# A change to a kernel

A Trainium2 kernel in raw Bass. Each change is traced through the code before it is run; then its result is given, and at the end why.

## The inputs

From the reference program:

~~~python
kernel_name = 'mk_decoder_preln_d1_seqx_r8_90e990'
~~~

The reference program's inputs, by name, type and shape:

~~~text
x: float32 [1, 1024, 128]
ctx_1024: float32 [1, 6404, 128]
L0_attn_down_w: float32 [128, 64]
L0_attn_down_b: float32 [64]
L0_attn_up_w: float32 [64, 128]
L0_attn_up_b: float32 [128]
L0_attn_norm1_w: float32 [64]
L0_attn_norm2_w: float32 [128]
L0_attn_qkv1_w: float32 [32, 96]
L0_attn_qkv1_b: float32 [96]
L0_attn_proj1_w: float32 [32, 32]
L0_attn_proj1_b: float32 [32]
L0_attn_rpb1: float32 [19, 8]
L0_attn_qkv2_w: float32 [32, 96]
L0_attn_qkv2_b: float32 [96]
L0_attn_proj2_w: float32 [32, 32]
L0_attn_proj2_b: float32 [32]
L0_attn_rpb2: float32 [39, 8]
L0_attn_ffn_w1: float32 [128, 256]
L0_attn_ffn_b1: float32 [256]
L0_attn_ffn_w2: float32 [256, 128]
L0_attn_ffn_b2: float32 [128]
L0_xattn_Wq: float32 [128, 128]
L0_ffn_router_w: float32 [128, 8]
L0_ffn_router_b: float32 [8]
L0_ffn_sw1: float32 [128, 256]
L0_ffn_sb1: float32 [256]
L0_ffn_sw2: float32 [256, 128]
L0_ffn_sb2: float32 [128]
L0_ffn_rw1: float32 [8, 128, 256]
L0_ffn_rb1: float32 [8, 256]
L0_ffn_rw2: float32 [8, 256, 128]
L0_ffn_rb2: float32 [8, 128]
~~~

## The kernel

This version passes the check below. Parts that the changes do not touch are left out, as marked.

~~~python
from contextlib import ExitStack
import concourse.bass as bass
from concourse import mybir
F32 = mybir.dt.float32
F32R = mybir.dt.float32r
BF16 = mybir.dt.bfloat16
ALU = mybir.AluOpType
ACT = mybir.ActivationFunctionType
AX = mybir.AxisListType
P = 128
T = 1024
D = 128
NT = T // P
HALVES = 2
TH = NT // HALVES
CH = T // HALVES
DI = 64
C = DI // 2
HD = 4
HID = 256
NC = HID // P
E = 8
EX = E + 1
ROWS = 3 * EX
QKV = 3 * C
# ... lines 26 to 34 stand in the diff
for _b in BRANCHES:
    _b["shift"] = _b["w"] // 2
    _b["slots"] = P // _b["groups"]
    _b["nh"] = 8 // _b["groups"]
    _b["cols"] = 3 * HD * _b["nh"]
    _b["chunks"] = -(-_b["w"] // 4)
    _b["first"] = (_b["shift"], _b["shift"] - _b["windows"][0] * _b["w"])
FRONT = -(-max(_b["windows"][0] * _b["w"] - _b["shift"] for _b in BRANCHES) // P)
# ... lines 43 to 49 stand in the diff
V_N2, V_B1, V_UPB, V_PB, V_N1, V_EB1 = 0, 1, 3, 4, 5, 7
NV = V_EB1 + EX * NC
R_DB, R_B2, R_RB = 0, DI, DI + D
NR = R_RB + E
# ... lines 54 to 63 left out
def spread(ap, axis, n):
    ap = ap.unsqueeze(axis)
    shape = list(ap.shape)
    shape[axis] = n
    return ap.broadcast_to(shape)
def decoder_layer(nc, x, x_cols, ctx, first, consts, proj_up, up_w, qkv_w, bias, late, moe_w1, moe_w2,
                  moe_b2, out):
    with ExitStack() as stack:
        def sb(name, shape, dt=F32):
            return stack.enter_context(nc.sbuf_tensor(name, shape, dt))
        def sem(name):
            return stack.enter_context(nc.semaphore(name))
# ... lines 76 to 79 left out
        down_sb, ident = first_sb[:, 0:DI + P], first_sb[:, DI + P:DI + 2 * P]
# ... lines 81 to 97 left out
        elems = [b["w"] * b["nh"] * b["w"] for b in BRANCHES]
# ... lines 99 to 101 left out
        minus_half = sb("minus_half", [P, NT])
# ... lines 103 to 108 stand in the diff
        xn = sb("xn", [P, NT, D])
        xs = sb("xs", [P, NT, D])
        ss = sb("ss", [P, NT])
        rstd1 = sb("rstd1", [P, NT])
        half_ident = sb("half_ident", [P, P])
# ... lines 114 to 118 left out
        xp = [sb(f"xp_{h}", [P, TH, D]) for h in range(2)]
        ss2 = [sb(f"ss2_{h}", [P, TH]) for h in range(2)]
        rstd2 = [sb(f"rstd2_{h}", [P, TH]) for h in range(2)]
        ffn_hids = sb("ffn_hids", [P, 2, NC, CH])
# ... lines 123 to 135 stand in the diff
        pr = sb("pr", [P, 2, T])
        prT = sb("prT", [P, 2, T])
# ... lines 138 to 144 stand in the diff
        lmx = [sb(f"lmx_{h}", [P, TH]) for h in range(2)]
        lsum = [sb(f"lsum_{h}", [P, TH]) for h in range(2)]
        gt = [sb(f"gt_{h}", [P, TH, E * E]) for h in range(2)]
        eq = [sb(f"eq_{h}", [P, TH, E * E]) for h in range(2)]
        wts = [sb(f"wts_{h}", [P, TH, ROWS]) for h in range(2)]
        wts_hi = [sb(f"wts_hi_{h}", [P, TH, EX], F32R) for h in range(2)]
        wT = sb("wT", [EX, CH])
        w_parts = sb("w_parts", [ROWS, CH], F32R)
        acc = sb("acc", [P, NT, D])
        x2 = [acc[:, h * TH:(h + 1) * TH, :] for h in range(2)]
        xT_sb = acc[:].rearrange("p t d -> p (t d)")
# ... lines 156 to 162 stand in the diff
        with ExitStack() as early:
# ... lines 164 to 186 stand in the diff
            xf_lo[h] = sb(f"xf_lo_{h}", [P, CH], F32R)
        ld_down = sem("ld_down")
# ... lines 189 to 205 left out
        cleared = sem("cleared")
# ... lines 207 to 209 left out
        w1_low_ready = sem("w1_low_ready")
# ... lines 211 to 214 left out
        bias_high = sem("bias_high")
# ... lines 216 to 231 left out
        win_ready = [[sem(f"win{b['w']}_ready_{h}") for h in range(HALVES)] for b in BRANCHES]
# ... lines 233 to 235 left out
        qk_ready = [sem("qk10_ready"), sem("qk20_ready")]
# ... lines 237 to 242 stand in the diff
        vn_ready = [sem("vn10_ready"), sem("vn20_ready")]
# ... lines 244 to 298 left out
        gated = sem("gated")
        high_ready = sem("high_ready")
        low_ready = sem("low_ready")
# ... lines 302 to 307 left out
        def window_sum(b, h):
            if b == 0:
                return ps[:, 4 * h + 1:4 * h + 2, 0:400]
# ... lines 311 to 320 stand in the diff
            return Z_BANKS[h][n % len(Z_BANKS[h])]
        def z_before(q):
            return max([p for p in range(q) if z_bank(p) == z_bank(q)], default=None)
        def hidden_at(q):
            n = q % (DEEP * NC)
            return hid[:, n // NC, n % NC, :]
        def part_at(parts, q):
            return parts[:, q % (DEEP * NC), :]
        def gate(h, e):
# ... lines 330 to 340 stand in the diff
            return 7 if k else bank(h, 3)
# ... lines 342 to 345 left out
        def ffn_at(h, c, k):
            a, z = PIECES[h][k]
            at = 0 if len(PIECES[h]) == 1 else c * (z - a) * P
# ... lines 349 to 384 left out
        def _(sp):
# ... lines 386 to 396 left out
            for h in range(HALVES):
                sp.wait_ge(wT_ready, h + 1)
                sp.dma_start(gate_rows[:, h * CH:(h + 1) * CH], wT[:]).then_inc(gates_stored, 16)
                sp.wait_ge(gates_stored, 16 * (h + 1))
                if h == 0:
                    sp.wait_ge(wv_ps[0], HALVES)
                    sp.wait_ge(wv_ps[1], HALVES)
                else:
# ... lines 405 to 411 stand in the diff
                for t in range(TH):
                    sp.wait_ge(x3_ready, h * TH + t + 1)
                    sp.dma_start(out_v[:, h * TH + t, :], acc[:, h * TH + t, :]).then_inc(stored, 16)
            sp.wait_ge(stored, 16 * NT)
        @block.gpsimd
        def _(pool):
            steps = [0]
            def step(ins):
                steps[0] += 1
                ins.then_inc(pool_step, 1)
            def settle():
                pool.wait_ge(pool_step, steps[0])
            pool.memset(zeros16[:], 0.0).then_inc(zeros_clear, 1)
# ... lines 425 to 430 stand in the diff
                settle()
# ... lines 432 to 494 left out
        def window_part(b, h):
            a, z = BRANCHES[b]["first"]
            cut = BRANCHES[b]["windows"][0] * BRANCHES[b]["w"] - a
            src = ps[0:C, 2 + 2 * b:4 + 2 * b, :].rearrange("p a n -> p (a n)")
# ... lines 499 to 502 left out
        def _(act):
# ... lines 504 to 507 left out
            def downc_copy():
                act.wait_ge(setup_ps, 1)
                act.activation(downc[:], ps[:, 7, 0:DI], ACT.Copy).then_inc(downc_ready, 1)
            def wqc_copy():
                act.wait_ge(wqc_ps, 1)
                act.activation(wqc, ps[:, 7, DI:DI + P], ACT.Copy).then_inc(wqc_ready, 1)
            def half_copy():
                act.wait_ge(ld_down, 16)
# ... lines 516 to 522 stand in the diff
                act.wait_ge(ld_vec, 16)
                dst, src = window_part(b, h)
                act.activation(dst, src, ACT.Copy, scale=cols_sb[0:C, V_N1 + b:V_N1 + b + 1]).then_inc(win_ready[b][h], 1)
            def qkv_copy(b, h):
                br = BRANCHES[b]
                act.wait_ge(qkv_ps[b], h + 1)
                src = ps[:, qkv_bank(b, h), 0:br["w"] * br["cols"]]
                src = src.rearrange("p (i c h) -> p c i h", i=br["w"], c=3 * HD)
# ... lines 531 to 541 left out
            def pu_copy():
                act.wait_ge(setup_ps, 2)
                act.wait_ge(cleared, 2)
                for b in range(2):
                    for g in range(4):
                        r = slice(32 * g, 32 * g + 32)
                        act.activation(pu[b][r, g, :], ps[r, 0, 128 * b:128 + 128 * b], ACT.Copy).then_inc(pu_ready, 1)
                act.activation(out_bias[:], ps[:, 0, 256:257], ACT.Identity,
                               bias=cols_sb[:, V_UPB:V_UPB + 1]).then_inc(out_bias_ready, 1)
            def v_copy():
                act.wait_ge(v_ps, 1)
                act.activation(v_sb[:].rearrange("p (a t) d -> p a (t d)", a=2), ps[:, 6:8, :],
# ... lines 554 to 560 stand in the diff
                act.wait_ge(vn_ready[b], h + 1)
                act.wait_ge(cleared, 4)
# ... lines 563 to 573 left out
            def xc20_copy(h):
# ... lines 575 to 577 left out
                at = MARGIN - br["first"][h]
                for a in range(2):
                    src = ps[:, bank(h, 2 + a), :].rearrange("p (i c s) -> p i c s", i=2, s=br["slots"])
                    src = src[:, :, 0:br["chunks"], 0:n]
                    dst = xcT[:, at:at + n * br["w"]].rearrange("p (s c i) -> p i c s", c=br["chunks"], i=4)
                    act.activation(dst[:, 2 * a:2 * a + 2], src, ACT.Identity,
                                   bias=out_bias[:, 0:1]).then_inc(xc20_ready, 1)
# ... lines 585 to 595 left out
            def ffn_gelu(h, c, k):
                a, z = PIECES[h][k]
                act.wait_ge(ffn_h_ps, ffn_count(h, c, k))
                act.activation(ffn_hid[h][:, c, a * P:z * P], ps[:, ffn_bank(h, c, k), ffn_at(h, c, k)], ACT.Gelu,
# ... lines 600 to 605 stand in the diff
            def softmax(t):
# ... lines 607 to 650 left out
            def b2_high():
                act.wait_ge(ld_b2, 16)
                act.activation(b2_parts[:], moe_b2_sb[:], ACT.Copy).then_inc(b2_high_ready, 1)
            def w2_high():
                act.wait_ge(ld_moe, 16)
                act.wait_ge(qk_ps[0], HALVES)
                act.wait_ge(qk_ps[1], HALVES)
                act.activation(w2_hi[:], moe_w2_sb[:], ACT.Copy).then_inc(w2_high_ready, 1)
            def moe_gelu(h, e, c):
# ... lines 660 to 675 stand in the diff
                    act.wait_ge(moe_ps, q - DEEP * NC + 1)
# ... lines 677 to 683 stand in the diff
            downc_copy()
# ... lines 685 to 706 left out
            xp_squares(0, 0)
# ... lines 708 to 713 stand in the diff
            ffn_gelu(0, 1, 0)
# ... lines 715 to 746 left out
            moe_high(0, 0, 1)
            moe_gelu(0, 2, 0)
            x1T_copy(1, 0)
# ... lines 750 to 782 stand in the diff
            moe_gelu(0, 7, 0)
            xf_high(1, 1)
            moe_gelu(0, 7, 1)
# ... lines 786 to 832 stand in the diff
            y_copy(1, 1, 2)
# ... lines 834 to 836 left out
        def _(dve):
            steps = [0]
            def step(ins):
                steps[0] += 1
                ins.then_inc(dve_step, 1)
            def settle():
                dve.wait_ge(dve_step, steps[0])
# ... lines 844 to 879 left out
            def window_cols20():
                dve.wait_ge(win_clear, 4)
                dve.wait_ge(win_ps[1], 1)
                dst, src = window_part(1, 0)
                dve.tensor_scalar(dst, src, cols_sb[0:C, V_N1 + 1:V_N1 + 2], None, ALU.mult).then_inc(win_ready[1][0], 1)
            def bias_low():
                dve.wait_ge(bias_high, 1)
                low = slice(BIAS_LOW, BIAS_MASK)
                dve.tensor_tensor(bias_parts[low, 0:BIAS_SEL], bias_sb[low, 0:BIAS_SEL],
                                  bias_parts[low, 0:BIAS_SEL].bitcast(F32), ALU.subtract).then_inc(bias_ready, 1)
            def xs_begin():
# ... lines 891 to 893 left out
                dve.tensor_tensor(xs[:], x_sb[:], spread(rows_sb[:, R_B2:R_B2 + D], 1, NT),
                                  ALU.add).then_inc(xs_begun, 1)
            def w1_low(a):
                dve.wait_ge(w1_high_ready, 1)
                n = EX // W1_CUTS
# ... lines 899 to 951 stand in the diff
                dve.wait_ge(wv_ps[b], h + 1)
                values = window_out(b, h).rearrange("p (d r) -> p d r", d=HD + 1)
                step(dve.reciprocal(stat[b][:, 1, :], values[:, HD, :]))
                settle()
# ... lines 956 to 959 left out
            def xc_add(h):
# ... lines 961 to 964 left out
                at = MARGIN - br["first"][h]
                for a in range(2):
                    chunks = br["chunks"] - a
                    src = ps[:, bank(h, a), :].rearrange("p (i c s) -> p i c s", i=2, s=br["slots"])
# ... lines 969 to 973 left out
            def xp_add(h, k):
# ... lines 975 to 978 left out
                src = ps[:, bank(h, 2), a * D:z * D].rearrange("p (t d) -> p t d", t=z - a)
                dve.tensor_tensor(xp[h][:, a:z, :], src, xn[:, hs, :], ALU.add).then_inc(xp_ready, z - a)
            def xp_norm(h, k):
                a, z = PIECES[h][k]
                dve.wait_ge(rstd2_ready, h * TH + z)
                dve.tensor_tensor(sq[h][:, a:z, :], xp[h][:, a:z, :], spread(rstd2[h][:, a:z], 2, D),
                                  ALU.mult).then_inc(h_ready, z - a)
# ... lines 986 to 991 stand in the diff
                                  ALU.add).then_inc(x1_ready, z - a)
                dve.wait_ge(x1_ready, h * TH + z)
                for t in range(a, z):
                    step(dve.bn_stats(st2[h][:, t, :], x1[h][:, t, :]))
# ... lines 996 to 1016 left out
            def x2_tile(t):
# ... lines 1018 to 1022 left out
                dve.scalar_tensor_tensor(x2[h][:, t % TH, :], value_cols(t), rden[:, t:t + 1],
                                         x1[h][:, t % TH, :], ALU.mult, ALU.add).then_inc(x2_ready, 1)
            def x2_moments(t):
                h = t // TH
                dve.wait_ge(x2_ready, t + 1)
                step(dve.bn_stats(st2[h][:, t % TH, :], x2[h][:, t % TH, :]))
                settle()
                dve.bn_aggr(mv3[:, t, :], st2[h][:, t % TH, :]).then_inc(stats3, 1)
# ... lines 1031 to 1036 stand in the diff
            def xf_low(h, n):
# ... lines 1038 to 1040 left out
                dve.tensor_tensor(xf_lo[h][:, a * P:z * P], xfT[h][:, a * P:z * P],
                                  xf_hi[h][:, a * P:z * P].bitcast(F32), ALU.subtract).then_inc(xf_low_ready, 1)
# ... lines 1043 to 1050 left out
            def router(h):
# ... lines 1052 to 1074 left out
                dve.tensor_tensor(wts[h][:, :, 2 * EX:ROWS], wts[h][:, :, 0:EX],
                                  wts_hi[h][:].bitcast(F32), ALU.subtract).then_inc(wts_ready, 1)
            def b2_low():
                low = slice(0, EX)
                dve.wait_ge(b2_high_ready, 1)
                dve.tensor_tensor(b2_parts[low, :], moe_b2_sb[low, :], b2_parts[low, :].bitcast(F32),
# ... lines 1081 to 1102 stand in the diff
                dve.wait_ge(y_tok_ps, h * TH + z)
                for t in range(a, z):
                    g = h * TH + t
                    dve.tensor_tensor(acc[:, g, :], ps[:, Y_BANKS[h][t], t * D:(t + 1) * D], acc[:, g, :],
                                      ALU.add).then_inc(x3_ready, 1)
# ... lines 1108 to 1114 left out
            xi_norm(1)
# ... lines 1116 to 1182 stand in the diff
            pT_copy(2)
# ... lines 1184 to 1201 left out
            moe_low(0, 0, 0)
            w2_low(0)
            w2_low(1)
            x1_moments(1, 0)
# ... lines 1206 to 1299 stand in the diff
            x3_tiles(1, 0, 1)
# ... lines 1301 to 1304 left out
        def _(pe):
            def mm(dst, lhs, rhs, start=True, stop=True):
                return pe.matmul(dst, lhs, rhs, start=start, stop=stop)
# ... lines 1308 to 1377 left out
            def proj_up():
# ... lines 1379 to 1383 left out
                mm(ps[:, 0, 256:257], upb_sb[:], cols_sb[0:DI, V_PB:V_PB + 1]).then_inc(setup_ps, 1)
            def qk_sum(b, h, n):
                banks = window_sum(b, h)
                if n == 0:
                    pe.wait_ge(qkv_act[b], h + 1)
                    if b == 1 and h == 0:
                        pe.wait_ge(win_ready[0][1], 1)
# ... lines 1391 to 1421 stand in the diff
                if part == parts - 1:
                    last.then_inc(wv_ps[b], 1)
            def v_rows():
                pe.wait_ge(g_ready, 1)
                for t in range(NT):
                    last = pe.transpose(ps[:, 6 + t // 4, (t % 4) * P:(t % 4 + 1) * P], kT[:, t * P:(t + 1) * P], ident)
                last.then_inc(v_ps, 1)
            def out_columns(b, h):
# ... lines 1430 to 1435 left out
                for c in range(br["chunks"]):
                    last = mm(ps[:, bank(h, 1 - b), c * s:(c + 1) * s],
# ... lines 1438 to 1570 left out
            def hidden(h, e, c):
# ... lines 1572 to 1586 left out
                mm(z, w1_hi[:, e, cols], xf_lo[h][:], start=False).then_inc(moe_h_ps, 1)
            def output(h, e, c):
                q = (h * EX + e) * NC + c
                if q == 0:
                    pe.wait_ge(xfT_ready, 2)
                    pe.wait_ge(w2_low_ready, W1_CUTS)
# ... lines 1593 to 1602 stand in the diff
                pe.wait_ge(y_ready, h * TH + z)
# ... lines 1604 to 1612 left out
                for t in range(a, z):
                    last = pe.transpose(ps[:, Y_BANKS[h][t], t * P:(t + 1) * P], x1T[h][:, t * P:(t + 1) * P], ident)
# ... lines 1615 to 1837 left out
def kernel(**inputs):
# ... lines 1839 to 1847 left out
    def grouped(n, groups):
        w = np.concatenate([attn(f"qkv{n}_w"), attn(f"qkv{n}_b")[None]], 0)
        return w.reshape(C + 1, 3, groups, -1, HD).transpose(0, 2, 1, 4, 3).reshape(C + 1, QKV)
# ... lines 1851 to 1857 stand in the diff
        apart = (i[:, None] < br["shift"]) != (i[None, :] < br["shift"])
# ... lines 1859 to 1866 stand in the diff
    cols[:, V_UPB] = attn("up_b")
    cols[:DI, V_PB] = np.concatenate([attn("proj1_b"), attn("proj2_b")])
    cols[:C, V_N1:V_N1 + 2] = attn("norm1_w").reshape(2, C).T
    b1 = np.concatenate([moe("sb1")[None], moe("rb1")], 0)
# ... lines 1871 to 1878 left out
    arrays = {
# ... lines 1880 to 1883 left out
        "consts": np.concatenate([np.tile(rows, (P, 1)), cols], 1),
        "proj_up": np.stack([np.stack([np.tile(attn(f"proj{n}_w").T, (1, 4)) for n in (1, 2)], 1),
# ... lines 1886 to 1902 left out
~~~

## The check

Each version is built for the chip and then run in the instruction-level simulator with its race detector on. The run must end, and the outputs must be finite and agree with the reference within bounds. A version can fail by a data race, a semaphore race, a deadlock, NaN or inf, wrong values, a read of memory that it has not written, or a refusal by the build. The simulator fills memory that was never written with NaN and refuses most reads of bytes that still belong to an earlier tile. The race detector takes semaphore waits and drains, with what follows from them, as order. Queue order serves between TensorE's matmuls and transposes, except in the row-tile case below; on another engine it does not order a compute instruction's write after an earlier compute instruction's read, whatever the distance. It also counts as data races, when nothing orders them, two engines on one PSUM bank and 32-partition quadrant, reads included; two matmuls from different row tiles of one tiling mode into one bank and quadrant; and two Pool instructions in which different Q7 cores both read or both write the same 16 partitions, the cores being counted from each operand's start partition. A wait on an engine's compute instruction covers its earlier compute instructions. Most reads of SBUF or PSUM bytes last written under another tensor's name are refused, padding included.

## Change 1, to the kernel above

~~~diff
--- before.py
+++ after.py
@@ -26,9 +26,7 @@
 DEEP = 3
 Z_BANKS = ((0, 1), (0, 1, 4, 5))
 Y_BANKS = ((6, 6, 6, 6), (2, 6, 7, 4))
-PAIRED = ((0, 0), (1, 0), (0, 1), (1, 1))
-HALVED = ((0, 0), (1, 0), (0, 1), (1, 1))
-QUARTERED = ()
+SOLO = ((0, 0), (1, 8))
 PIECES = (((0, 2), (2, 4)), ((0, 4),))
 MASKED = -(2.0 ** 100)
 BRANCHES = (dict(w=10, groups=2, windows=(52, 51)), dict(w=20, groups=4, windows=(27, 25)))
@@ -43,7 +41,7 @@
 PARTS = (slice(0, FRONT), slice(FRONT, NT))
 BIAS_AT = (BRANCHES[1]["w"] * BRANCHES[1]["nh"] * BRANCHES[1]["w"], 0)
 BIAS_SEL = BIAS_AT[0] + BRANCHES[0]["w"] * BRANCHES[0]["nh"] * BRANCHES[0]["w"]
-BIAS_COLS = BIAS_SEL + 2 * P
+BIAS_COLS = BIAS_SEL + 2 * HALVES * P
 BIAS_LOW, BIAS_MASK, BIAS_ROWS = 32, 64, 65
 XCOLS = 640
 MARGIN = BRANCHES[1]["shift"]
@@ -103,6 +101,7 @@
         downc = sb("downc", [P, DI])
         pu = [sb(f"pu{b['w']}", [P, 4, D]) for b in BRANCHES]
         out_bias = sb("out_bias", [P, 1])
+        table = sb("table", [P, 1])
         st = sb("st", [P, NT, 6])
         mv = sb("mv", [P, NT, 2])
         rstd0 = sb("rstd0", [P, NT])
@@ -123,13 +122,19 @@
         ffn_hid = [ffn_hids[:, h] for h in range(2)]
         gates_late = ffn_hids[:].rearrange("p a c n -> p (a c) n")
         bias_sb = ffn_hids[0:BIAS_ROWS].rearrange("p a c n -> p (a c n)")[:, 0:BIAS_COLS]
-        hid = sb("hid", [P, DEEP, NC, CH])
-        x1 = [sb(f"x1_{h}", [P, TH, D]) for h in range(2)]
+        room = sb("room", [P, DEEP * NC * CH + 5 * CH])
+        hid = room[:, 0:DEEP * NC * CH].rearrange("p (a c n) -> p a c n", a=DEEP, c=NC)
+        def room_columns(n):
+            at = DEEP * NC * CH + n * CH
+            return room[:, at:at + CH]
+        def room_tokens(n):
+            return room_columns(n).rearrange("p (t d) -> p t d", t=TH)
+        x1 = [sb("x1_0", [P, TH, D]), room_tokens(0)]
         st2 = [sb(f"st2_{h}", [P, TH, 6]) for h in range(2)]
         mv2 = [sb(f"mv2_{h}", [P, TH, 2]) for h in range(2)]
         rstd3 = [sb(f"rstd3_{h}", [P, TH]) for h in range(2)]
-        xl = [sb(f"xl_{h}", [P, TH, D]) for h in range(2)]
-        x1T = [sb(f"x1T_{h}", [P, CH]) for h in range(2)]
+        xl = [room_tokens(1), room_tokens(2)]
+        x1T = [sb("x1T_0", [P, CH]), room_columns(3)]
         kT = sb("kT", [P, T])
         gT = sb("gT", [P, T])
         v_sb = sb("v_sb", [P, NT, D])
@@ -138,7 +143,7 @@
         nmx = sb("nmx", [P, NT])
         den = sb("den", [P, NT])
         rden = sb("rden", [P, NT])
-        xfT = [sb(f"xfT_{h}", [P, CH]) for h in range(2)]
+        xfT = [sb("xfT_0", [P, CH]), room_columns(4)]
         mv3 = sb("mv3", [P, NT, 2])
         rstd4 = sb("rstd4", [P, NT])
         lg = [sb(f"lg_{h}", [P, TH, E]) for h in range(2)]
@@ -156,7 +161,7 @@
         pr_cols = pr[:].rearrange("p a n -> p (a n)")
         ctx_sb = pr_cols[:, 0:T + D]
         ctxT_sb, wqT_sb, wqc = ctx_sb[:, 0:T], ctx_sb[:, T:T + D], pr_cols[:, T + D:T + 2 * D]
-        winT = [hid[0:C + 1].rearrange("p a c n -> p (a c n)")[:, 0:HALVES * XCOLS],
+        winT = [room[0:C + 1, 0:HALVES * XCOLS],
                 prT[0:C + 1].rearrange("p a n -> p (a n)")[:, 0:HALVES * XCOLS]]
         w1_hi = sb("w1_hi", [P, EX, HID], F32R)
         w1_lo = sb("w1_lo", [P, EX, HID], F32R)
@@ -164,23 +169,27 @@
             def under(name, shape, dt=F32):
                 return early.enter_context(nc.sbuf_tensor(name, shape, dt))
             moe_w1_sb = under("moe_w1_sb", [P, EX, HID])
-            prod = [under(f"prod{b['w']}", [P, HD + 1, n]) for b, n in zip(BRANCHES, elems)]
+            prod_first = [under(f"prod{b['w']}", [P, HD + 1, n]) for b, n in zip(BRANCHES, elems)]
             qkv = [[under(f"qkv{b['w']}_{h}", [P, 3 * HD, b["w"], b["nh"]]) for h in range(2)] for b in BRANCHES]
             moe_w2_sb = under("moe_w2_sb", [P, EX, NC, D])
-            bias_parts = under("bias_parts", [BIAS_ROWS, BIAS_COLS], F32R)
+            bias_parts = under("bias_parts", [P, BIAS_COLS], F32R)
             xi = under("xi", [P, NT, DI])
             xi2 = under("xi2", [P, NT, DI])
             hT, sq = [None] * HALVES, [None] * HALVES
             for h in range(HALVES):
                 hT[h] = under(f"hT_{h}", [P, CH])
                 sq[h] = under(f"sq_{h}", [P, TH, D])
-        sc = [prod[b][:, HD, :] for b in range(2)]
+        w1_room = moe_w1_sb[:].rearrange("p e n -> p (e n)")
+        second = [w1_room[:, 0:(HD + 1) * elems[0]],
+                  room[:, HALVES * XCOLS:HALVES * XCOLS + (HD + 1) * elems[1]]]
+        prod = [[prod_first[b], second[b].rearrange("p (d n) -> p d n", d=HD + 1)] for b in range(2)]
+        sc = [[prod[b][h][:, HD, :] for h in range(HALVES)] for b in range(2)]
         w2_lo = sb("w2_lo", [P, EX, NC, D], F32R)
         gates = sb("gates", [P, E, CH])
         high = sb("high", [P, DEEP * NC, CH], F32R)
         low = sb("low", [P, DEEP * NC, CH], F32R)
         w2_hi = sb("w2_hi", [P, EX, NC, D], F32R)
-        sb("between", [P, 160])
+        sb("between", [P, 160 + HALVES * P])
         xf_hi, xf_lo = [None] * HALVES, [None] * HALVES
         for h in range(HALVES):
             xf_hi[h] = sb(f"xf_hi_{h}", [P, CH], F32R)
@@ -237,6 +246,8 @@
         qk_ps = [sem("qk10_ps"), sem("qk20_ps")]
         wv_ready = [sem("wv10_ready"), sem("wv20_ready")]
         va_ready = [sem("va10_ready"), sem("va20_ready")]
+        bias_clear = sem("bias_clear")
+        table_loaded = sem("table_loaded")
         wv_ps = [sem("wv10_ps"), sem("wv20_ps")]
         sc_ready = [sem("sc10_ready"), sem("sc20_ready")]
         exp_ready = [sem("exp10_ready"), sem("exp20_ready")]
@@ -311,10 +322,6 @@
             return ps[:, 4 * h + 2:4 * h + 4, 0:400]
         def window_out(b, h):
             return ps[:, 4 * h + 1 - b, 0:(HD + 1) * BRANCHES[b]["w"] * BRANCHES[b]["nh"]]
-        def qk_parts(b, h):
-            return 2 if (b, h) in PAIRED else HD
-        def qk_count(b, h):
-            return sum(1 if (b, u) in PAIRED else HD for u in range(h))
         W1_CUTS = 3
         def z_bank(q):
             h, n = q // (EX * NC), q % (EX * NC)
@@ -330,11 +337,25 @@
             if h == 0:
                 return gates[:, e - 1, :]
             return gates_late[:, e - 1, :] if e <= E // 2 else gates[:, e - 1 - E // 2, :]
-        def gated_count(h, e):
-            return NC * (h * E + e)
+        def parts(h, e):
+            return ((0, 1), (1, 2)) if (h, e) in SOLO else ((0, NC),)
+        def part_of(h, e, c):
+            return c if (h, e) in SOLO else 0
+        def part_count(h, e, c):
+            before = sum(len(parts(n // EX, n % EX)) for n in range(h * EX + e))
+            return before + part_of(h, e, c) + 1
+        def part_count_at(q):
+            n, c = q // NC, q % NC
+            return part_count(n // EX, n % EX, c)
+        def gated_count(h, e, c):
+            before = sum(len(parts(n // EX, n % EX)) for n in range(h * EX + e) if n % EX)
+            return before + part_of(h, e, c) + 1
+        def hidden_part(h, e, a, z):
+            return hid[:, (h * EX + e) % DEEP, a:z, :]
+        def split_part(split, h, e, a, z):
+            n = (h * EX + e) % DEEP * NC
+            return split[:, n + a:n + z, :]
         XF_PARTS = ((0, 3), (3, 4))
-        def halved(b, h):
-            return (b, h) in HALVED
         def bank(h, n):
             return 4 * h + n
         def columns_bank(h, k):
@@ -405,7 +426,7 @@
                     sp.wait_ge(ffn_ps, NT)
                 for e in range(1, EX):
                     if h and e > E // 2:
-                        sp.wait_ge(gated, gated_count(0, e - E // 2))
+                        sp.wait_ge(gated, gated_count(0, e - E // 2, NC - 1))
                     sp.dma_start(gate(h, e), gate_rows[e:e + 1, h * CH:(h + 1) * CH].broadcast_to([P, CH])).then_inc(ld_gate[h][e - 1], 16)
             out_v = out.rearrange("o (t p) d -> (o p) t d", p=P)
             for h in range(HALVES):
@@ -425,6 +446,9 @@
             step(pool.memset(minus_half[:], -0.5))
             pool.memset(pu[0][:], 0.0).then_inc(cleared, 1)
             pool.memset(pu[1][:], 0.0).then_inc(cleared, 1)
+            pool.wait_ge(cleared, 2)
+            pool.memset(bias_parts[BIAS_MASK:P, :].bitcast(F32), 0.0).then_inc(bias_clear, 1)
+            pool.wait_ge(bias_clear, 1)
             settle()
             def rstd(dst, src, scale, eps, ready, count=1):
                 step(pool.tensor_scalar(dst, src, scale, eps, ALU.mult, ALU.add))
@@ -516,7 +540,8 @@
                 act.activation(half_ident[:], ident, ACT.Copy, scale=0.5).then_inc(half_ready, 1)
             def bias_split():
                 act.wait_ge(ld_bias, 16)
-                act.activation(bias_parts[:], bias_sb, ACT.Copy).then_inc(bias_high, 1)
+                act.wait_ge(bias_clear, 1)
+                act.activation(bias_parts[0:BIAS_ROWS, :], bias_sb, ACT.Copy).then_inc(bias_high, 1)
             def window_cols(b, h):
                 act.wait_ge(win_ps[b], h + 1)
                 act.wait_ge(win_clear, 4)
@@ -554,7 +579,10 @@
                                ACT.Copy).then_inc(v_ready, 1)
             def window_exp(b, h):
                 act.wait_ge(sc_ready[b], h + 1)
-                act.activation(sc[b], sc[b], ACT.Exp).then_inc(exp_ready[b], 1)
+                act.activation(sc[b][h], sc[b][h], ACT.Exp).then_inc(exp_ready[b], 1)
+            def gelu_table():
+                act.wait_ge(ld_down, 16)
+                act.activation(table[:], ident[:, 0:1], ACT.Gelu).then_inc(table_loaded, 1)
             def ox_copy(b, h):
                 br = BRANCHES[b]
                 w, n = br["w"], br["nh"] * HD
@@ -600,6 +628,8 @@
                                bias=cols_sb[:, V_B1 + c:V_B1 + c + 1]).then_inc(ffn_h_ready, z - a)
             def x1T_copy(h, k):
                 a, z = PIECES[h][k]
+                if h:
+                    act.wait_ge(wv_ps[1], HALVES)
                 act.wait_ge(x1T_ps, h * TH + z)
                 act.activation(x1T[h][:, a * P:z * P], ps[:, columns_bank(h, k), a * P:z * P],
                                ACT.Copy).then_inc(x1T_ready, z - a)
@@ -660,16 +690,18 @@
                 q = (h * EX + e) * NC + c
                 act.wait_ge(moe_h_ps, q + 1)
                 if q >= DEEP * NC:
-                    act.wait_ge(low_ready, q - DEEP * NC + 1)
+                    act.wait_ge(low_ready, part_count_at(q - DEEP * NC))
                 else:
                     act.wait_ge(qkv_ps[0], HALVES)
+                    act.wait_ge(wv_ps[1], HALVES)
                 i = V_EB1 + e * NC + c
                 act.activation(hidden_at(q), ps[:, z_bank(q), :], ACT.Gelu,
                                bias=cols_sb[:, i:i + 1]).then_inc(moe_h_ready, 1)
-            def moe_high(h, e, c):
-                q = (h * EX + e) * NC + c
+            def moe_high(h, e, k=0):
+                a, z = parts(h, e)[k]
+                q = (h * EX + e) * NC + z - 1
                 if e:
-                    act.wait_ge(gated, gated_count(h, e - 1) + c + 1)
+                    act.wait_ge(gated, gated_count(h, e, z - 1))
                 else:
                     act.wait_ge(moe_h_ready, q + 1)
                 if q >= DEEP * NC:
@@ -677,7 +709,7 @@
                 else:
                     act.wait_ge(wv_ps[0], HALVES)
                     act.wait_ge(wv_ps[1], HALVES)
-                act.activation(part_at(high, q), hidden_at(q), ACT.Copy).then_inc(high_ready, 1)
+                act.activation(split_part(high, h, e, a, z), hidden_part(h, e, a, z), ACT.Copy).then_inc(high_ready, 1)
             def y_copy(h, a, z):
                 act.wait_ge(moe_ps, (h + 1) * EX * NC)
                 act.activation(x1T[h][:, a * P:z * P], ps[:, 2 + h, a * P:z * P], ACT.Copy).then_inc(y_ready, z - a)
@@ -708,6 +740,7 @@
             b2_high()
             xp_squares(0, 1)
             window_exp(1, 1)
+            gelu_table()
             hT_copy(0, 0)
             hT_copy(0, 1)
             ffn_gelu(0, 0, 0)
@@ -750,33 +783,27 @@
             moe_gelu(0, 2, 1)
             moe_gelu(0, 3, 0)
             softmax(4)
-            moe_high(0, 1, 0)
-            moe_high(0, 1, 1)
+            moe_high(0, 1)
             pT_copy(4)
             softmax(5)
             moe_gelu(0, 3, 1)
             moe_gelu(0, 4, 0)
-            moe_high(0, 2, 0)
             moe_gelu(0, 4, 1)
             pT_copy(5)
             softmax(6)
-            moe_high(0, 2, 1)
+            moe_high(0, 2)
             w_split(0)
-            moe_high(0, 3, 0)
-            moe_high(0, 3, 1)
-            moe_high(0, 4, 0)
+            moe_high(0, 3)
             pT_copy(6)
             softmax(7)
             moe_gelu(0, 5, 0)
             moe_gelu(0, 5, 1)
             pT_copy(7)
-            moe_high(0, 4, 1)
-            moe_high(0, 5, 0)
+            moe_high(0, 4)
             moe_gelu(0, 6, 0)
-            moe_high(0, 5, 1)
+            moe_high(0, 5)
             xf_high(1, 0)
             xfT_copy(1, 0)
-            moe_high(0, 6, 0)
             xfT_copy(1, 1)
             moe_gelu(0, 6, 1)
             router_exp(1)
@@ -786,47 +813,37 @@
             moe_gelu(0, 8, 0)
             moe_gelu(0, 8, 1)
             wT_copy(1)
-            moe_high(0, 6, 1)
-            moe_high(0, 7, 0)
-            moe_high(0, 7, 1)
+            moe_high(0, 6)
+            moe_high(0, 7)
             moe_gelu(1, 0, 0)
             moe_gelu(1, 0, 1)
-            moe_high(0, 8, 0)
-            moe_high(0, 8, 1)
-            moe_high(1, 0, 0)
-            moe_high(1, 0, 1)
+            moe_high(0, 8)
+            moe_high(1, 0)
             moe_gelu(1, 1, 0)
             moe_gelu(1, 1, 1)
             moe_gelu(1, 2, 0)
             moe_gelu(1, 2, 1)
             w_split(1)
             moe_gelu(1, 3, 0)
-            moe_high(1, 1, 0)
-            moe_high(1, 1, 1)
-            moe_high(1, 2, 0)
-            moe_high(1, 2, 1)
-            moe_high(1, 3, 0)
+            moe_high(1, 1)
+            moe_high(1, 2)
             moe_gelu(1, 3, 1)
             moe_gelu(1, 4, 0)
             moe_gelu(1, 4, 1)
             moe_gelu(1, 5, 0)
             moe_gelu(1, 5, 1)
-            moe_high(1, 3, 1)
-            moe_high(1, 4, 0)
+            moe_high(1, 3)
             moe_gelu(1, 6, 0)
             moe_gelu(1, 6, 1)
             moe_gelu(1, 7, 0)
-            moe_high(1, 4, 1)
-            moe_high(1, 5, 0)
-            moe_high(1, 5, 1)
-            moe_high(1, 6, 0)
+            moe_high(1, 4)
+            moe_high(1, 5)
             y_copy(0, 0, 4)
-            moe_high(1, 6, 1)
-            moe_high(1, 7, 0)
+            moe_high(1, 6)
             moe_gelu(1, 7, 1)
             moe_gelu(1, 8, 0)
             moe_gelu(1, 8, 1)
-            moe_high(1, 7, 1)
+            moe_high(1, 7)
             moe_high(1, 8, 0)
             moe_high(1, 8, 1)
             y_copy(1, 0, 1)
@@ -899,53 +916,45 @@
                 e = slice(a * n, (a + 1) * n)
                 dve.tensor_tensor(w1_lo[:, e], moe_w1_sb[:, e], w1_hi[:, e].bitcast(F32),
                                   ALU.subtract).then_inc(w1_low_ready, 1)
-            SHAPE = "p (j i h) -> p j i h"
-            def window_product(b, h, d):
+            SHAPE = "p d (j i h) -> p d j i h"
+            def window_product(b, h):
                 br = BRANCHES[b]
                 w, nh = br["w"], br["nh"]
                 dve.wait_ge(qkv_act[b], h + 1)
-                if h:
-                    dve.wait_ge(wv_ps[b], h)
-                q = qkv[b][h][:, d]
-                k = qkv[b][h][:, HD + d]
-                product = dve.tensor_tensor(prod[b][:, d, :].rearrange(SHAPE, i=w, h=nh),
-                                            spread(q, 1, w), spread(k, 2, w), ALU.mult)
-                if qk_parts(b, h) == HD:
-                    product.then_inc(qk_ready[b], 1)
-                else:
-                    step(product)
+                if (b, h) == (0, 1):
+                    dve.wait_ge(w1_low_ready, W1_CUTS)
+                q = qkv[b][h][:, 0:HD]
+                k = qkv[b][h][:, HD:2 * HD]
+                step(dve.tensor_tensor(prod[b][h][:, 0:HD, :].rearrange(SHAPE, i=w, h=nh),
+                                       spread(q, 2, w), spread(k, 3, w), ALU.mult))
             def window_pairs(b, h):
                 settle()
-                dve.tensor_tensor(prod[b][:, 0:2, :], prod[b][:, 0:2, :], prod[b][:, 2:4, :],
+                dve.tensor_tensor(prod[b][h][:, 0:2, :], prod[b][h][:, 0:2, :], prod[b][h][:, 2:4, :],
                                   ALU.add).then_inc(qk_ready[b], 1)
             def window_scores(b, h):
                 w = BRANCHES[b]["w"]
                 dve.wait_ge(qk_ps[b], h + 1)
                 scores = window_sum(b, h).rearrange("p a (j r) -> p a j r", j=w // (b + 1))
-                rows4 = sc[b].rearrange("p (a j r) -> p a j r", a=b + 1, j=w // (b + 1))
+                rows4 = sc[b][h].rearrange("p (a j r) -> p a j r", a=b + 1, j=w // (b + 1))
                 top = stat[b][:, 0, :]
                 step(dve.tensor_reduce(top, scores.rearrange("p a j r -> p r a j"), AX.XY, ALU.max))
                 settle()
                 dve.tensor_tensor(rows4, scores, spread(spread(top, 1, w // (b + 1)), 1, b + 1),
                                   ALU.subtract).then_inc(sc_ready[b], 1)
-            def window_weighted(b, h, d):
+            def window_weighted(b, h):
                 br = BRANCHES[b]
                 w, nh = br["w"], br["nh"]
-                if d == 0:
-                    dve.wait_ge(exp_ready[b], h + 1)
-                v = qkv[b][h][:, 2 * HD + d]
-                dve.tensor_tensor(prod[b][:, d, :].rearrange(SHAPE, i=w, h=nh), sc[b].rearrange(SHAPE, i=w, h=nh),
-                                  spread(v, 2, w), ALU.mult).then_inc(wv_ready[b], 1)
+                dve.wait_ge(exp_ready[b], h + 1)
+                dve.wait_ge(qk_ps[b], h + 1)
+                v = qkv[b][h][:, 2 * HD:3 * HD]
+                weights = sc[b][h].rearrange("p (j i h) -> p j i h", i=w, h=nh)
+                dve.tensor_tensor(prod[b][h][:, 0:HD, :].rearrange(SHAPE, i=w, h=nh), spread(weights, 1, HD),
+                                  spread(v, 3, w), ALU.mult).then_inc(wv_ready[b], 1)
             def value_add(b, h):
-                dve.wait_ge(wv_ready[b], HD * (h + 1))
+                dve.wait_ge(wv_ready[b], h + 1)
                 n = elems[b] // 2
-                added = dve.tensor_tensor(prod[b][:, :, 0:n], prod[b][:, :, 0:n], prod[b][:, :, n:2 * n], ALU.add)
-                if (b, h) in QUARTERED:
-                    step(added)
-                    settle()
-                    n //= 2
-                    added = dve.tensor_tensor(prod[b][:, :, 0:n], prod[b][:, :, 0:n], prod[b][:, :, n:2 * n], ALU.add)
-                added.then_inc(va_ready[b], 1)
+                dve.tensor_tensor(prod[b][h][:, :, 0:n], prod[b][h][:, :, 0:n], prod[b][h][:, :, n:2 * n],
+                                  ALU.add).then_inc(va_ready[b], 1)
             def window_values(b, h):
                 br = BRANCHES[b]
                 w, nh = br["w"], br["nh"]
@@ -986,6 +995,8 @@
             def x1_moments(h, k):
                 a, z = PIECES[h][k]
                 dve.wait_ge(ffn_ps, h * TH + z)
+                if h:
+                    dve.wait_ge(wv_ps[1], HALVES)
                 dve.wait_ge(xs_ready, h * TH + z)
                 src = ps[:, tokens_bank(h, k), a * D:z * D].rearrange("p (t d) -> p t d", t=z - a)
                 dve.tensor_tensor(x1[h][:, a:z, :], src, xs[:, h * TH + a:h * TH + z, :],
@@ -1031,6 +1042,8 @@
             def x2_norm(t):
                 h = t // TH
                 dve.wait_ge(stats3, t + 1)
+                if t == 0:
+                    dve.wait_ge(wv_ps[1], HALVES)
                 dve.wait_ge(rstd4_ready, t + 1)
                 dve.tensor_scalar(xl[h][:, t % TH, :], x2[h][:, t % TH, :], mv3[:, t, 0:1], rstd4[:, t:t + 1],
                                   ALU.subtract, ALU.mult).then_inc(xf_ready, 1)
@@ -1081,22 +1094,26 @@
                                   ALU.subtract).then_inc(b2_ready, 1)
             def w2_low(a):
                 dve.wait_ge(w2_high_ready, 1)
+                dve.wait_ge(wv_ps[0], HALVES)
                 n = EX // W1_CUTS
                 e = slice(a * n, (a + 1) * n)
                 dve.tensor_tensor(w2_lo[:, e], moe_w2_sb[:, e], w2_hi[:, e].bitcast(F32),
                                   ALU.subtract).then_inc(w2_low_ready, 1)
-            def moe_gate(h, e, c):
-                q = (h * EX + e) * NC + c
+            def moe_gate(h, e, k=0):
+                a, z = parts(h, e)[k]
+                q = (h * EX + e) * NC + z - 1
                 dve.wait_ge(ld_gate[h][e - 1], 16)
                 dve.wait_ge(moe_h_ready, q + 1)
-                dve.tensor_tensor(hidden_at(q), hidden_at(q), gate(h, e), ALU.mult).then_inc(gated, 1)
-            def moe_low(h, e, c):
-                q = (h * EX + e) * NC + c
-                dve.wait_ge(high_ready, q + 1)
+                dve.tensor_tensor(hidden_part(h, e, a, z), hidden_part(h, e, a, z), spread(gate(h, e), 1, z - a),
+                                  ALU.mult).then_inc(gated, 1)
+            def moe_low(h, e, k=0):
+                a, z = parts(h, e)[k]
+                q = (h * EX + e) * NC + z - 1
+                dve.wait_ge(high_ready, part_count(h, e, z - 1))
                 if q >= DEEP * NC:
                     dve.wait_ge(moe_ps, q - DEEP * NC + 1)
-                dve.tensor_tensor(part_at(low, q), hidden_at(q), part_at(high, q).bitcast(F32),
-                                  ALU.subtract).then_inc(low_ready, 1)
+                dve.tensor_tensor(split_part(low, h, e, a, z), hidden_part(h, e, a, z),
+                                  split_part(high, h, e, a, z).bitcast(F32), ALU.subtract).then_inc(low_ready, 1)
             def x3_tiles(h, a, z):
                 dve.wait_ge(xf_ready, TH * (h + 1))
                 dve.wait_ge(x2_ready, TH * (h + 1))
@@ -1116,67 +1133,43 @@
             window_cols20()
             bias_low()
             w1_low(0)
-            window_product(1, 0, 0)
-            window_product(1, 0, 2)
-            window_product(1, 0, 1)
-            window_product(1, 0, 3)
+            window_product(1, 0)
             w1_low(1)
             window_pairs(1, 0)
             w1_low(2)
-            window_product(0, 0, 3)
-            window_product(0, 0, 0)
+            window_product(0, 0)
             xs_begin()
-            window_product(0, 0, 2)
-            window_product(0, 0, 1)
             window_pairs(0, 0)
             window_scores(1, 0)
             window_scores(0, 0)
-            window_weighted(1, 0, 0)
-            window_weighted(1, 0, 1)
-            window_weighted(1, 0, 2)
-            window_weighted(1, 0, 3)
+            window_weighted(1, 0)
             value_add(1, 0)
-            window_weighted(0, 0, 0)
-            window_weighted(0, 0, 1)
-            window_weighted(0, 0, 2)
-            window_weighted(0, 0, 3)
+            window_weighted(0, 0)
             value_add(0, 0)
             window_values(1, 0)
-            window_product(1, 1, 1)
-            window_product(1, 1, 3)
+            window_product(1, 1)
             window_values(0, 0)
-            window_product(1, 1, 2)
-            window_product(1, 1, 0)
             window_pairs(1, 1)
-            window_product(0, 1, 0)
+            window_product(0, 1)
             xc_add(0)
-            window_product(0, 1, 1)
-            window_product(0, 1, 3)
             xp_add(0, 0)
-            window_product(0, 1, 2)
             xp_add(0, 1)
             window_scores(1, 1)
             xp_norm(0, 0)
             window_pairs(0, 1)
             xp_norm(0, 1)
-            window_weighted(1, 1, 0)
-            window_weighted(1, 1, 1)
-            window_weighted(1, 1, 2)
-            window_weighted(1, 1, 3)
+            window_weighted(1, 1)
             value_add(1, 1)
             x1_moments(0, 0)
             x1_moments(0, 1)
             row_max(0)
             window_scores(0, 1)
             row_max(1)
-            window_weighted(0, 1, 0)
+            window_weighted(0, 1)
             pT_copy(0)
             window_values(1, 1)
             row_max(2)
-            window_weighted(0, 1, 1)
-            window_weighted(0, 1, 2)
             x2_tile(0)
-            window_weighted(0, 1, 3)
             value_add(0, 1)
             x2_tile(1)
             row_max(3)
@@ -1206,94 +1199,63 @@
             w2_low(2)
             moe_low(0, 0, 1)
             row_max(4)
-            moe_gate(0, 1, 0)
-            moe_gate(0, 1, 1)
+            moe_gate(0, 1)
             pT_copy(4)
             row_max(5)
-            moe_gate(0, 2, 0)
-            moe_gate(0, 2, 1)
-            moe_gate(0, 3, 0)
-            moe_low(0, 1, 0)
-            moe_low(0, 1, 1)
+            moe_gate(0, 2)
+            moe_low(0, 1)
             pT_copy(5)
             x2_tile(4)
-            moe_low(0, 2, 0)
             row_max(6)
             x2_moments(4)
-            moe_gate(0, 3, 1)
-            moe_gate(0, 4, 0)
-            moe_gate(0, 4, 1)
+            moe_gate(0, 3)
+            moe_gate(0, 4)
             pT_copy(6)
             x2_tile(5)
             row_max(7)
             x2_moments(5)
-            moe_low(0, 2, 1)
-            moe_low(0, 3, 0)
-            moe_low(0, 3, 1)
+            moe_low(0, 2)
+            moe_low(0, 3)
             x2_norm(4)
             pT_copy(7)
             x2_tile(6)
             x2_moments(6)
             x2_norm(5)
-            moe_low(0, 4, 0)
-            moe_gate(0, 5, 0)
             x2_norm(6)
             b2_low()
-            moe_gate(0, 5, 1)
+            moe_gate(0, 5)
             x2_tile(7)
             x2_moments(7)
-            moe_gate(0, 6, 0)
             x2_norm(7)
-            moe_low(0, 4, 1)
-            moe_low(0, 5, 0)
-            moe_low(0, 5, 1)
+            moe_low(0, 4)
+            moe_low(0, 5)
             router_logits(1)
             router(1)
             xf_low(1, 0)
             xf_low(1, 1)
-            moe_gate(0, 6, 1)
-            moe_gate(0, 7, 0)
-            moe_gate(0, 7, 1)
-            moe_low(0, 6, 0)
-            moe_low(0, 6, 1)
-            moe_gate(0, 8, 0)
-            moe_gate(0, 8, 1)
-            moe_low(0, 7, 0)
-            moe_low(0, 7, 1)
-            moe_low(0, 8, 0)
-            moe_low(0, 8, 1)
-            moe_low(1, 0, 0)
-            moe_low(1, 0, 1)
-            moe_gate(1, 1, 0)
-            moe_gate(1, 1, 1)
-            moe_gate(1, 2, 0)
-            moe_gate(1, 2, 1)
-            moe_gate(1, 3, 0)
-            moe_low(1, 1, 0)
-            moe_low(1, 1, 1)
-            moe_low(1, 2, 0)
-            moe_low(1, 2, 1)
-            moe_low(1, 3, 0)
-            moe_gate(1, 3, 1)
-            moe_gate(1, 4, 0)
-            moe_gate(1, 4, 1)
-            moe_gate(1, 5, 0)
-            moe_gate(1, 5, 1)
-            moe_low(1, 3, 1)
-            moe_low(1, 4, 0)
-            moe_gate(1, 6, 0)
-            moe_gate(1, 6, 1)
-            moe_gate(1, 7, 0)
-            moe_low(1, 4, 1)
-            moe_low(1, 5, 0)
-            moe_low(1, 5, 1)
-            moe_low(1, 6, 0)
-            moe_low(1, 6, 1)
-            moe_low(1, 7, 0)
-            moe_gate(1, 7, 1)
+            moe_gate(0, 6)
+            moe_gate(0, 7)
+            moe_low(0, 6)
+            moe_gate(0, 8)
+            moe_low(0, 7)
+            moe_low(0, 8)
+            moe_low(1, 0)
+            moe_gate(1, 1)
+            moe_gate(1, 2)
+            moe_low(1, 1)
+            moe_low(1, 2)
+            moe_gate(1, 3)
+            moe_gate(1, 4)
+            moe_gate(1, 5)
+            moe_low(1, 3)
+            moe_gate(1, 6)
+            moe_low(1, 4)
+            moe_low(1, 5)
+            moe_low(1, 6)
+            moe_gate(1, 7)
             moe_gate(1, 8, 0)
             moe_gate(1, 8, 1)
-            moe_low(1, 7, 1)
+            moe_low(1, 7)
             moe_low(1, 8, 0)
             moe_low(1, 8, 1)
             x3_tiles(0, 0, 4)
@@ -1391,31 +1353,27 @@
                     if b == 1 and h == 1:
                         pe.wait_ge(v_ready, 1)
                 pe.wait_ge(half_ready, 1)
-                pe.wait_ge(qk_ready[b], qk_count(b, h) + (1 if (b, h) in PAIRED else n + 1))
-                src = prod[b][:, n, :]
+                pe.wait_ge(qk_ready[b], h + 1)
+                src = prod[b][h][:, n, :]
                 for a in range(b + 1):
-                    last = mm(banks[:, a, :], half_ident[:], src[:, 400 * a:400 * a + 400],
-                              start=(n == 0), stop=(n == qk_parts(b, h) - 1))
-                if n == qk_parts(b, h) - 1:
+                    last = mm(banks[:, a, :], half_ident[:], src[:, 400 * a:400 * a + 400], start=(n == 0), stop=(n == 1))
+                if n == 1:
                     last.then_inc(qk_ps[b], 1)
                 if n == 0:
                     pe.wait_ge(bias_ready, 1)
-                    k = BIAS_ROWS if h == 0 else BIAS_MASK
+                    sel = BIAS_SEL + (2 * h + b) * P
                     for a in range(b + 1):
                         at = BIAS_AT[b] + 400 * a
-                        mm(banks[:, a, :], bias_parts[0:k, BIAS_SEL + b * P:BIAS_SEL + (b + 1) * P],
-                           bias_parts[0:k, at:at + 400], start=False, stop=False)
+                        mm(banks[:, a, :], bias_parts[:, sel:sel + P], bias_parts[:, at:at + 400],
+                           start=False, stop=False)
             def value_sum(b, h, part=0, parts=1):
                 w = BRANCHES[b]["w"]
                 if b == 1 and h == 0:
                     pe.wait_ge(pu_ready, 8)
                     pe.wait_ge(out_bias_ready, 1)
-                if halved(b, h):
-                    pe.wait_ge(va_ready[b], sum(halved(b, u) for u in range(h + 1)))
-                    w //= 4 if (b, h) in QUARTERED else 2
-                else:
-                    pe.wait_ge(wv_ready[b], HD * (h + 1))
-                src = prod[b][:].rearrange("p d (j r) -> p d j r", j=BRANCHES[b]["w"])
+                pe.wait_ge(va_ready[b], h + 1)
+                w //= 2
+                src = prod[b][h][:, :, :].rearrange("p d (j r) -> p d j r", j=BRANCHES[b]["w"])
                 dst = window_out(b, h).rearrange("p (d r) -> p d r", d=HD + 1)
                 for j in range(part * w // parts, (part + 1) * w // parts):
                     last = mm(dst, ident, src[:, :, j, :], start=(j == 0), stop=(j == w - 1))
@@ -1593,10 +1551,10 @@
                 if e == 0 and h == 1:
                     pe.wait_ge(wT_ready, 1)
                 y = ps[:, 2 + h, :]
-                pe.wait_ge(high_ready, q + 1)
+                pe.wait_ge(high_ready, part_count(h, e, c))
                 mm(y, w2_hi[:, e, c, :], part_at(high, q), start=(e == 0 and c == 0), stop=False)
                 mm(y, w2_lo[:, e, c, :], part_at(high, q), start=False, stop=False)
-                pe.wait_ge(low_ready, q + 1)
+                pe.wait_ge(low_ready, part_count(h, e, c))
                 last = mm(y, w2_hi[:, e, c, :], part_at(low, q), start=False, stop=(e == EX - 1 and c == NC - 1))
                 last.then_inc(moe_ps, 1)
             def y_tokens(h, a, z):
@@ -1851,7 +1809,7 @@
     bias = np.zeros((BIAS_ROWS, BIAS_COLS), f)
     for b, (n, br) in enumerate(zip((1, 2), BRANCHES)):
         w, g, nh = br["w"], br["groups"], br["nh"]
-        at, sel = BIAS_AT[b], BIAS_SEL + b * P
+        at, sels = BIAS_AT[b], [BIAS_SEL + (2 * h + b) * P for h in range(HALVES)]
         i = np.arange(w)
         r = attn(f"rpb{n}")[i[:, None] - i[None, :] + w - 1]
         r = r.reshape(w, w, g, nh).transpose(2, 1, 0, 3).reshape(g, -1)
@@ -1859,8 +1817,9 @@
         bias[BIAS_MASK, at:at + r.shape[1]] = np.where(np.repeat(apart[:, :, None], nh, 2), f(-100), f(0)).reshape(-1)
         for k in (0, BIAS_LOW):
             bias[k:k + g, at:at + r.shape[1]] = r
-            bias[k:k + g, sel:sel + P] = np.arange(P) // br["slots"] == np.arange(g)[:, None]
-        bias[BIAS_MASK, sel:sel + P] = np.arange(P) % br["slots"] == 0
+            for sel in sels:
+                bias[k:k + g, sel:sel + P] = np.arange(P) // br["slots"] == np.arange(g)[:, None]
+        bias[BIAS_MASK, sels[0]:sels[0] + P] = np.arange(P) % br["slots"] == 0
     cols = np.zeros((P, NV), f)
     cols[:, V_N2] = attn("norm2_w")
     cols[:, V_B1:V_B1 + NC] = attn("ffn_b1").reshape(NC, P).T
~~~

### Trace

1. The diff, hunk by hunk:
   - Constants: `SOLO` replaces the pairing tuples; `BIAS_COLS` becomes 1200 + 512 = 1712.
   - `table` is added. `room` holds `hid`, `x1[1]`, `xl`, `x1T[1]`, `xfT[1]` and `winT[0]`.
   - The second-half `prod[b][1]` goes into `moe_w1_sb` and `room`. `bias_parts` has 128 rows, and `between` grows by 256.
   - Semaphores `bias_clear` and `table_loaded` are new.
   - Helpers `parts`, `part_count`, `hidden_part` and `split_part` are new and `gated_count` is redefined; the SP wait uses the new count.
   - Pool zeroes `bias_parts[64:128]`; `bias_split` writes rows 0:65; `gelu_table` is added.
   - `moe_high`, `moe_gate` and `moe_low` work on whole experts outside `SOLO`, `moe_gelu` changes its waits, and the ACT and DVE call lists are shortened and reordered.
   - Window functions on DVE handle four depths at once. PE `qk_sum`, `value_sum` and `output` change their waits.
   - The host bias gets one selector per half and branch.

2. Room. `hid` takes columns 0:3072, `x1[1]` 3072:3584, `xl` 3584:4608, `x1T[1]` 4608:5120 and `xfT[1]` 5120:5632. With `elems[1]` = 20·2·20 = 800, `prod[1][1]` takes 1280:5280, clear of `winT[0]` at 0:1280. Could a later tenant overwrite it before PE has read it? `moe_gelu`, `x1_moments(1,..)`, `x1T_copy(1,..)` and `x2_norm(0)` each gain `wait_ge(wv_ps[1], HALVES)`. `xfT_copy(1, 0)` follows such a wait on ACT. This closes.

3. `prod[0][1]` takes 2000 of the 2304 columns of `moe_w1_sb`. `window_product(0, 1)` waits `w1_low_ready` 3, and `w1_low` waited `w1_high_ready`, so both readers are done. `w2_lo` lies on the same 2304 columns, and `w2_low` now waits `wv_ps[0]` 2. This closes.

4. Early layout. `bias_parts` grows by 256 columns and `between` by the same 256, so `xf_hi[0]` begins at 12544 + 2304 + 416 = 15264. `hT[0]` begins at 12528 + 1712 + 512 + 512 = 15264. The alignment is kept. `w2_high` still waits both `qk_ps`, which cover the bias matmuls.

5. Bias. Rows 65:128 are zeroed by Pool, and ACT waits `bias_clear` before writing rows 0:65. PE waits `bias_ready`, which follows `bias_high` and so `bias_clear`. For h = 1 the selector's mask row stays zero, which gives what 64 rows gave before. `bias_sb` needs 1712 of 2048 columns. The memset is written through a `bitcast(F32)` view of an F32R tensor; whether the builder wants a rounded producer there is not shown.

6. Operand shapes. `window_product` on b = 1 has k as [d 40][j 2][i 0][h 1]. Since 20·2 = 40, d and j merge, leaving three free dimensions; q also has three, and the output is contiguous. The Trainium skill's page on DVE operands gives the tensor-tensor layout three 3-D patterns. The merged forms have three free dimensions, as the old k operand had; whether the builder merges them is not printed.

7. Window semaphores. `window_pairs` raises `qk_ready[b]` once per half, and PE waits h + 1. `wv_ready` is raised once per half, and `value_add` waits h + 1. `window_weighted` waits `qk_ps[b]` h + 1 before overwriting products that PE reads. These close.

8. Counts in the expert loop. `part_count` is 1 and 2 for (0,0), 3 for (0,1), 10 for (0,8), 11 for (1,0), 14 for (1,3) and 15 for (1,4). `gated_count` is 1 for (0,1), 8 for (0,8) and 9 for (1,1). The DVE and ACT calls go in that order, so each number names the intended instruction.

9. Can the merged calls form a cycle? The crucial wait is in `moe_gelu`: `act.wait_ge(low_ready, part_count_at(q - DEEP * NC))`, with DEEP·NC = 6. It asks for the low split of the expert three back, and that asks for its high split (`dve.wait_ge(high_ready, part_count(h, e, z - 1))`), issued on the same ACT queue.
   - `moe_gelu(0, 3, 0)`: q = 6, asks low 1. `moe_high(0, 0, 0)` is the first high part, and DVE lists its `moe_low` well before. Fine.
   - `moe_gelu(0, 4, 0)`: q = 8, asks low 3, expert (0,1). `moe_high(0, 1)` is earlier in the list. Fine.
   - `moe_gelu(0, 5, 0)`: asks 4, and `moe_high(0, 2)` is earlier. Fine.
   - `moe_gelu(0, 6, 0)`: asks 5, and `moe_high(0, 3)` is earlier. Fine.
   - `moe_gelu(0, 7, 0)` and `(0, 8, 0)`: ask 6 and 7; `moe_high(0, 4)` and `(0, 5)` are earlier. Fine.
   - `moe_gelu(1, 0, 0)`: asks 8, and `moe_high(0, 6)` is earlier. Fine.

10. Second half, ACT order: `moe_high(0, 8)`, `moe_high(1, 0)`, gelus of (1,1), (1,2) and (1,3,0), `moe_high(1, 1)`, `moe_high(1, 2)`, gelus (1,3,1) to (1,5,1), `moe_high(1, 3)`, `moe_gelu(1, 6, 0)`, `moe_gelu(1, 6, 1)`, `moe_gelu(1, 7, 0)`, `moe_high(1, 4)`.
    - `moe_gelu(1, 6, 0)`: q = 30, 30 − 6 = 24, expert (1,3), asks 14. `moe_high(1, 3)` is the fourteenth high and earlier. Fine.
    - `moe_gelu(1, 7, 0)`: q = (9 + 7)·2 = 32, 32 − 6 = 26, n = 13, expert (1,4), c = 0. `part_count` = (2 + 12) + 0 + 1 = 15.

11. Who raises `low_ready` to 15? Experts (0,0) give 2, (0,1) to (0,8) bring it to 10, and (1,0) to (1,3) to 14. The fifteenth is `moe_low(1, 4)` on DVE. It waits `high_ready` 15, raised only by `moe_high(1, 4)`. That call stands directly after `moe_gelu(1, 7, 0)` on ACT, which takes its stream in order. ACT therefore waits for DVE and DVE for ACT.

12. Did the split form escape this? Before, `moe_high(1, 4, 0)` stood ahead of `moe_gelu(1, 6, 0)`, and `moe_gelu(1, 7, 0)` asked only for `low_ready` 27, the part (1,4,0). The diff removes that early half and puts the merged call where (1,4,1) was. (1,4) is not in `SOLO`, so nothing supplies half of it earlier.

13. Remaining places. `moe_high(1, 8, 0)` and `(1, 8, 1)` match `SOLO`. `moe_high` waits `moe_ps` for z − 1, which covers both chunks. The PE expert order is left out, so whether an earlier `output` blocks on the later `moe_low(0, 2)` cannot be told.

14. Ranking. The ACT/DVE cycle at `moe_gelu(1, 7, 0)` is certain on every schedule, since semaphore increments depend only on queue order. The room overlaps are closed by the `wv_ps` waits, and the builder doubts of steps 5 and 6 are only possibilities. The forecast is a hang.

Verdict before the run: it deadlocks (chance of passing: 3 in 100).

### Result

The version deadlocked.

~~~text
DeadlockException: Deadlock detected!
simulate(): machine quiescent with 30 timeline(s) still parked — deadlock:
  core 0 I-1141: parked on SemWait { wait: SyncWait { sync_type: semaphore, id: 249, ant_name: Some("high_ready"), wait_mode: sem_ge_imm, wait_value: Some(15), wait_reg: None }, receive_overhead_ns: 11 }
  core 0 I-2290: parked on SemWait { wait: SyncWait { sync_type: semaphore, id: 249, ant_name: Some("high_ready"), wait_mode: sem_ge_imm, wait_value: Some(15), wait_reg: None }, receive_overhead_ns: 29 }
  core 0 I-2394: parked on SemWait { wait: SyncWait { sync_type: semaphore, id: 96, ant_name: Some("barrier_Pool_Activation_PE_DVE_SP_gather"), wait_mode: sem_ge_imm, wait_value: Some(4), wait_reg: None }, receive_overhead_ns: 8 }
  core 0 I-585: parked on SemWait { wait: SyncWait { sync_type: semaphore, id: 250, ant_name: Some("low_ready"), wait_mode: sem_ge_imm, wait_value: Some(15), wait_reg: None }, receive_overhead_ns: 8 }
  core 0 I-587: par
~~~

## Trying a fix

Steps 10 to 12 found it. `low_ready` 15 (I-585) is the wait of `moe_gelu(1, 7, 0)`. `high_ready` 15 (I-1141, I-2290) is what `moe_low(1, 4)` and likely `output(1, 4, 0)` await. The message is cut after I-587. `moe_high(1, 4)` must come first.

~~~diff
--- before.py
+++ after.py
@@ -836,6 +836,6 @@
             moe_gelu(1, 6, 0)
             moe_gelu(1, 6, 1)
+            moe_high(1, 4)
             moe_gelu(1, 7, 0)
-            moe_high(1, 4)
             moe_high(1, 5)
             y_copy(0, 0, 4)
~~~

`moe_high(1, 4)` needs `gated` 12 and `moe_ps` 22, neither of which needs `moe_gelu(1, 7, 0)`. It then raises `high_ready` to 15, `moe_low(1, 4)` raises `low_ready` to 15, and the gelu proceeds. Increment order and space stay unchanged. Later calls ask `low_ready` 15 and 16, both supplied in time. The risk is the left-out PE order, chiefly an `output(1, 7, 0)` ahead of `hidden(1, 8, 1)`, and wrong values or a race in the unseen tail. Chance of passing: 88 in 100.

The patched version passed the check.

The run confirms that the swap removes the cycle and that no second fault was hidden behind it in the check; the patched version was not run on a chip. The patch cures the fault, moves one call and keeps every merged call. It gives up only having `moe_gelu(1, 7, 0)` queued ahead of the split of expert (1, 4). The left-out PE order, which the forecast named as a risk, did not bring the hang back.

## Why change 1 failed

The rule: on an in-order queue, an instruction that waits on another engine's result must stand behind whatever that result needs from its own queue. It comes from the code's waits. Before the change, `moe_high(1, 4, 0)` stood before `moe_gelu(1, 6, 0)` and protected these lines. The Trainium skill's PSUM page calls the ScalarE and VectorE queues strict FIFO, and its hangs page names unsatisfiable waits as a cause, so a chip would hang too (not run).

The trace in hindsight. The forecast was right, and for the real cause: steps 10, 11 and 12 decided it, and they hold. The patched version settles the doubts of steps 5 and 6 as far as the check goes: the memset through `bitcast(F32)` and the merged operands are built. The room overlaps of step 2 pass its race detector. Step 13 left the PE order open because its lines are left out; the patched version passes without an edit on PE.

To carry over. When two half-sized instructions are merged on an in-order queue, recompute every wait that one half used to satisfy, and check that the merged producer still stands ahead of each instruction on its own queue whose wait depends on it through another engine.
